# A change to a kernel

A Trainium2 kernel in Tile for eight cores. Each change is traced through the code before it is run; then its result is given, and at the end why.

## The inputs

From the reference program:

~~~python
kernel_name = 'mk_recurrent_d1_jaxref_r8_e57d2d'
~~~

The reference program's inputs, by name, type and shape, before any split over the cores:

~~~text
L0_attn_x: bfloat16 [1, 1024, 256]
L0_attn_Wq: bfloat16 [256, 256]
L0_attn_Wk: bfloat16 [256, 256]
L0_attn_Wv: bfloat16 [256, 256]
L0_attn_Wo: bfloat16 [256, 256]
L0_attn_lambda_q1: bfloat16 [16]
L0_attn_lambda_k1: bfloat16 [16]
L0_attn_lambda_q2: bfloat16 [16]
L0_attn_lambda_k2: bfloat16 [16]
L0_attn_g: bfloat16 [32]
L0_ffn_gate_w: bfloat16 [16, 256]
L0_ffn_expert_bias: bfloat16 [16]
L0_ffn_w1: bfloat16 [16, 256, 176]
L0_ffn_w2: bfloat16 [16, 176, 256]
L0_ffn_w3: bfloat16 [16, 256, 176]
L0_ffn_sw1: bfloat16 [256, 352]
L0_ffn_sw2: bfloat16 [352, 256]
L0_ffn_sw3: bfloat16 [256, 352]
~~~

## The kernel

This version passes the check below.

~~~python
import math
import concourse.bass as bass
from concourse import mybir
F32 = mybir.dt.float32
BF = mybir.dt.bfloat16
ALU = mybir.AluOpType
ACTF = mybir.ActivationFunctionType
AX = mybir.AxisListType
ET = mybir.EngineType
LAMBDA_INIT = 0.8 - 0.6 * math.exp(-0.3 * 12)
EPS = 1e-5
NEG = -1.0e30
GROUPS = [list(range(8))]
def input_shard_spec():
    return {"L0_attn_x": (None, ("core_a", "core_b", "hbm"), None)}
def kernel(tc, ins, outs):
    nc = tc.nc
    out = outs[0]
    ins = {k: v[tuple(slice(None) for _ in v.shape)] for k, v in ins.items()}
    x = ins["L0_attn_x"]
    V, A, T, G, S = nc.vector, nc.scalar, nc.tensor, nc.gpsimd, nc.sync
    with (
        tc.sbuf_pool(name="sb", bufs=1) as sb,
        tc.psum_pool(name="ps", bufs=1) as ps,
        tc.manual_schedule(engines={ET.PE, ET.Activation, ET.DVE, ET.Pool, ET.SP}),
    ):
        def tile(shape, dt, name, **kw):
            return sb.tile(shape, dt, name=name, **kw)
        def sm(name, dt=F32, n=512):
            return ps.tile([128, n], dt, tag="sm", bufs=3, name=name)
        def after(inst, dep, why):
            tc.add_manual_dep(inst.ins, dep.ins.name,
                              mybir.DependencyInfo(mybir.DependencyClass.Sync, mybir.DependencyReason.DATA),
                              reason=why)
        xo = tile([128, 256], BF, "xo")
        wq = tile([128, 2, 256], BF, "wq")
        wk = tile([128, 2, 256], BF, "wk")
        wv = tile([128, 2, 256], BF, "wv")
        gw = tile([16, 256], BF, "gw")
        biasb = tile([128, 16], BF, "biasb")
        w1 = tile([128, 16, 2, 176], BF, "w1")
        w3 = tile([128, 16, 2, 176], BF, "w3")
        sw1 = tile([128, 2, 352], BF, "sw1")
        sw3 = tile([128, 2, 352], BF, "sw3")
        w2 = tile([128, 22, 256], BF, "w2")
        sw2 = tile([128, 3, 256], BF, "sw2")
        wo = tile([128, 2, 256], BF, "wo")
        lamv = tile([128, 4, 16], BF, "lamv")
        gv = tile([128, 1], BF, "gv")
        ident = tile([128, 128], BF, "ident")
        ones = tile([128, 128], BF, "ones")
        epsc = tile([128, 1], F32, "epsc")
        expo = tile([128, 8], F32, "expo")
        warm = tile([128, 512], BF, "warm")
        srcQ = tile([128, 4, 128], BF, "srcQ")
        srcK = tile([128, 4, 128], BF, "srcK")
        srcV = tile([128, 8, 33], BF, "srcV")
        qa = tile([64, 8, 128], BF, "qa")
        ka = tile([64, 8, 128], BF, "ka")
        vA = tile([128, 8, 33], BF, "vA")
        os_ = tile([128, 8, 32], BF, "os_")
        orx = tile([128, 8, 32], BF, "orx")
        hb = tile([128, 25 * 128], BF, "hb")
        def pk(name, e=None):
            s = ins[name] if e is None else ins[name][e]
            if e is None:
                return s.rearrange("(p k) c -> p k c", k=2)
            return s.rearrange("e (p k) c -> p e k c", k=2)
        A.dma_start(out=wk[:], in_=pk("L0_attn_Wk"))
        S.dma_start(out=xo[:], in_=x[0])
        S.dma_start(out=wq[:], in_=pk("L0_attn_Wq"))
        A.dma_start(out=wv[:], in_=pk("L0_attn_Wv"))
        S.dma_start(out=gw[:], in_=ins["L0_ffn_gate_w"])
        S.dma_start(out=biasb[:], in_=ins["L0_ffn_expert_bias"].partition_broadcast(128))
        def load_pair(g):
            e = slice(2 * g, 2 * g + 2)
            return (S.dma_start(out=w1[:, e], in_=pk("L0_ffn_w1", e)),
                    S.dma_start(out=w3[:, e], in_=pk("L0_ffn_w3", e)))
        for g in range(3):
            load_pair(g)
        V.memset(warm[:], 0.0)
        V.memset(epsc[:], EPS)
        V.memset(expo[:], -0.5)
        V.memset(srcK[:], 1.0)
        V.memset(srcV[:], 1.0)
        V.memset(hb[:, 3168:3200], 0.0)
        G.memset(ident[:], 0.0)
        G.affine_select(out=ident[:], in_=ident[:], compare_op=ALU.not_equal, fill=1.0,
                        base=0, pattern=[[-1, 128]], channel_multiplier=1)
        G.memset(ones[:], 1.0)
        pw = ps.tile([128, 1024], F32, tag="sp", bufs=2, name="pw")
        for i in range(7):
            T.matmul(pw[:, 0:512], lhsT=warm[:, 0:128], rhs=warm[:], start=True, stop=True)
        with tc.collective(replica_groups=GROUPS, shared_outs=[qa[:], ka[:], vA[:]], sems=3) as cc:
            st = tile([128, 6], F32, "st")
            mv = tile([128, 2], F32, "mv")
            rstd = tile([128, 1], F32, "rstd")
            xn = tile([128, 256], BF, "xn")
            xoT = tile([128, 2, 128], BF, "xoT")
            xrT = tile([128, 2, 128], BF, "xrT")
            gT = tile([128, 2, 16], BF, "gT")
            wqp = tile([128, 2, 2, 128], BF, "wqp")
            wkp = tile([128, 2, 2, 128], BF, "wkp")
            for k in range(2):
                G.tensor_copy(wkp[:, k].rearrange("p s (h d) -> p s h d", h=8),
                              wk[:, k].rearrange("p (h s d) -> p s h d", h=8, s=2))
                A.copy(wqp[:, k].rearrange("p s (h d) -> p s h d", h=8),
                       wq[:, k].rearrange("p (h s d) -> p s h d", h=8, s=2))
            prt = sm("prt", BF, 1024)
            for k in range(2):
                T.transpose(prt[:, 128 * k : 128 * k + 128], xo[:, k::2], ident[:])
            V.bn_stats(out=st[:], in_=xo[:])
            V.bn_aggr(out=mv[:], in_=st[:])
            A.activation(rstd[:], mv[:, 1:2], ACTF.Sqrt, bias=epsc[:])
            V.reciprocal(rstd[:], rstd[:])
            V.tensor_scalar(out=xn[:], in0=xo[:], scalar1=mv[:, 0:1], scalar2=rstd[:],
                            op0=ALU.subtract, op1=ALU.mult)
            A.copy(xrT[:], prt[:, 0:256].rearrange("p (k t) -> p k t", k=2))
            pt = sm("pt", BF, 1024)
            for k in range(2):
                T.transpose(pt[:, 128 * k : 128 * k + 128], xn[:, k::2], ident[:])
            V.tensor_copy(xoT[:], pt[:, 0:256].rearrange("p (k t) -> p k t", k=2))
            pqk = ps.tile([128, 1024], F32, tag="sp", bufs=2, name="pqk")
            for i, w in ((2, wkp), (3, wkp), (0, wqp), (1, wqp)):
                o0 = 512 * (i // 2) + 128 * (i % 2)
                for k in range(2):
                    T.matmul(pqk[:, o0 : o0 + 128], lhsT=w[:, k, i % 2, :],
                             rhs=xoT[:, k, :], start=(k == 0), stop=(k == 1))
            pv = sm("pv")
            for k in range(2):
                T.matmul(pv[:, 0:256], lhsT=xoT[:, k, :], rhs=wv[:, k, :], start=(k == 0), stop=(k == 1))
            qv = srcQ[:].rearrange("p (s z) t -> p z s t", z=2)
            kv = srcK[:].rearrange("p (s z) t -> p z s t", z=2)
            kcp = V.tensor_copy(kv[:, 0], pqk[:, 512:768].rearrange("p (s t) -> p s t", s=2))
            A.copy(qv[:, 0], pqk[:, 0:256].rearrange("p (s t) -> p s t", s=2))
            for s in range(2):
                V.scalar_tensor_tensor(out=srcQ[:, 2 * s + 1, :], in0=srcK[:, 2 * s, :], scalar=-1.0,
                                       in1=pqk[:, 128 * s : 128 * s + 128], op0=ALU.mult, op1=ALU.mult)
            A.copy(srcV[:, :, 0:32], pv[:, 0:256].rearrange("p (h d) -> p h d", h=8))
            pat = "R (S a) c t -> S (c a) R t"
            ik = cc.remote_dma_broadcast_einops(ka[:], srcK[:], remote_sem=cc.sems[0], rearrange=pat)
            iq = cc.remote_dma_broadcast_einops(qa[:], srcQ[:], remote_sem=cc.sems[1], rearrange=pat)
            iv = cc.remote_dma_broadcast_einops(vA[:], srcV[:], remote_sem=cc.sems[2], rearrange="R p S f -> S p R f")
            cc.wait_inc(cc.sems[0], ik, acquire=[ka[:]])
            cc.wait_inc(cc.sems[1], iq, acquire=[qa[:]])
            cc.wait_inc(cc.sems[2], iv, acquire=[vA[:]])
        first = True
        for g in range(3, 8):
            d = load_pair(g)
            if first:
                after(d[0], kcp, "weights behind the exchange")
                first = False
        S.dma_start(out=sw1[:], in_=pk("L0_ffn_sw1"))
        S.dma_start(out=sw3[:], in_=pk("L0_ffn_sw3"))
        w2f = ins["L0_ffn_w2"].rearrange("e h d -> (e h) d").rearrange("(k p) d -> p k d", p=128)
        S.dma_start(out=w2[:, 0:8], in_=w2f[:, 0:8])
        S.dma_start(out=w2[:, 8:16], in_=w2f[:, 8:16])
        S.dma_start(out=w2[:, 16:22], in_=w2f[:, 16:22])
        S.dma_start(out=sw2[:, 0:2], in_=ins["L0_ffn_sw2"][0:256].rearrange("(k p) d -> p k d", p=128))
        S.dma_start(out=sw2[0:96, 2], in_=ins["L0_ffn_sw2"][256:352])
        S.dma_start(out=wo[:], in_=ins["L0_attn_Wo"].rearrange("(k p) c -> p k c", p=128))
        for i, n in enumerate(("q1", "k1", "q2", "k2")):
            G.dma_start(out=lamv[:, i, :], in_=ins["L0_attn_lambda_" + n].partition_broadcast(128))
        for i in range(4):
            G.dma_start(out=gv[32 * i : 32 * i + 32, :], in_=ins["L0_attn_g"].unsqueeze(1))
        pg = sm("pg", BF, 1024)
        for k in range(2):
            T.transpose(pg[:, 16 * k : 16 * k + 16], gw[:, k::2], ident[0:16, 0:16])
        V.tensor_copy(gT[:], pg[:, 0:32].rearrange("p (k e) -> p k e", k=2))
        pl = sm("pl")
        for k in range(2):
            T.matmul(pl[:, 0:16], lhsT=xrT[:, k, :], rhs=gT[:, k, :], start=(k == 0), stop=(k == 1))
        for k in range(2):
            T.matmul(pl[:, 16:32], lhsT=ones[:], rhs=gT[:, k, :], start=(k == 0), stop=(k == 1))
        gsum = tile([128, 16], F32, "gsum")
        lg = tile([128, 16], F32, "lg")
        hr = tile([128, 1], F32, "hr")
        sc = tile([128, 16], F32, "sc")
        sel = tile([128, 16], F32, "sel")
        gs = tile([128, 8], F32, "gs")
        m8 = tile([128, 8], F32, "m8")
        gm = tile([128, 4], F32, "gm")
        mk = tile([128, 16], F32, "mk")
        m8b = tile([128, 8], F32, "m8b")
        cw = tile([128, 16], F32, "cw")
        cs_ = tile([128, 1], F32, "cs_")
        V.memset(gs[:], NEG)
        V.tensor_scalar(out=hr[:], in0=rstd[:], scalar1=0.5, scalar2=None, op0=ALU.mult)
        V.tensor_scalar(out=gsum[:], in0=pl[:, 16:32], scalar1=mv[:, 0:1], scalar2=None, op0=ALU.mult)
        V.tensor_tensor(out=lg[:], in0=pl[:, 0:16], in1=gsum[:], op=ALU.subtract)
        A.activation(sc[:], lg[:], ACTF.Tanh, scale=hr[:])
        V.tensor_scalar(out=sc[:], in0=sc[:], scalar1=0.5, scalar2=0.5, op0=ALU.mult, op1=ALU.add)
        V.tensor_add(sel[:], sc[:], biasb[:])
        V.tensor_reduce(out=gs[:, 0:4], in_=sel[:].rearrange("p (g e) -> p g e", g=4), axis=AX.X, op=ALU.max)
        V.max(out=m8[:], in_=gs[:])
        V.tensor_scalar(out=gm[:], in0=gs[:, 0:4], scalar1=m8[:, 1:2], scalar2=None, op0=ALU.is_ge)
        V.tensor_scalar(out=gm[:], in0=gm[:], scalar1=-1.0, scalar2=1.0e30, op0=ALU.add, op1=ALU.mult)
        V.tensor_tensor(out=mk[:].rearrange("p (g e) -> p g e", g=4), in0=sel[:].rearrange("p (g e) -> p g e", g=4),
                        in1=gm[:].unsqueeze(2).to_broadcast([128, 4, 4]), op=ALU.add)
        V.max(out=m8b[:], in_=mk[:])
        V.scalar_tensor_tensor(out=cw[:], in0=mk[:], scalar=m8b[:, 3:4], in1=sc[:], op0=ALU.is_ge, op1=ALU.mult,
                               accum_out=cs_[:])
        V.reciprocal(cs_[:], cs_[:])
        V.tensor_scalar(out=cw[:], in0=cw[:], scalar1=cs_[:], scalar2=0.5, op0=ALU.mult, op1=ALU.mult)
        def ffn_group(g):
            pa = sm("pa")
            pb = sm("pb")
            for k in range(2):
                for pp, w, sw in ((pa, w1, sw1), (pb, w3, sw3)):
                    rhs = w[:, 2 * g : 2 * g + 2, k, :] if g < 8 else sw[:, k, :]
                    o_ = pp[:, 0:352].rearrange("p (a b) -> p a b", a=2) if g < 8 else pp[:, 0:352]
                    T.matmul(o_, lhsT=xoT[:, k, :], rhs=rhs, start=(k == 0), stop=(k == 1))
            th = tile([128, 352], BF, "th", tag="th", bufs=3)
            u = tile([128, 352], BF, "u", tag="u", bufs=3)
            A.activation(th[:], pa[:, 0:352], ACTF.Tanh, scale=0.5)
            V.scalar_tensor_tensor(out=u[:], in0=th[:], scalar=1.0, in1=pa[:, 0:352], op0=ALU.add, op1=ALU.mult)
            hs = hb[:, 352 * g : 352 * g + 352]
            if g < 8:
                for e in range(2):
                    c = slice(176 * e, 176 * e + 176)
                    V.scalar_tensor_tensor(out=hs[:, c], in0=u[:, c], scalar=cw[:, 2 * g + e : 2 * g + e + 1],
                                           in1=pb[:, c], op0=ALU.mult, op1=ALU.mult)
            else:
                V.scalar_tensor_tensor(out=hs, in0=u[:], scalar=0.5, in1=pb[:, 0:352], op0=ALU.mult, op1=ALU.mult)
        for g in range(3):
            ffn_group(g)
        lm = tile([128, 2, 16], F32, "lm")
        ls = tile([128, 2, 1], F32, "ls")
        nlam = tile([128, 1], F32, "nlam")
        gsc = tile([128, 1], F32, "gsc")
        wos = tile([128, 2, 256], BF, "wos")
        def lam_part():
            lv = lamv[:].rearrange("p (a b) d -> p a b d", b=2)
            V.tensor_mul(lm[:], lv[:, :, 0, :], lv[:, :, 1, :])
            V.tensor_reduce(out=ls[:], in_=lm[:], axis=AX.X, op=ALU.add)
            A.activation(ls[:], ls[:], ACTF.Exp)
            V.tensor_scalar(out=nlam[:], in0=ls[:, 1, :], scalar1=ls[:, 0, :], scalar2=-LAMBDA_INIT,
                            op0=ALU.subtract, op1=ALU.add)
            V.tensor_scalar(out=gsc[:], in0=gv[:], scalar1=0.5 * (1.0 - LAMBDA_INIT), scalar2=None, op0=ALU.mult)
        units = []
        for q in range(4):
            units.append((q, q))
            units += [(q, i) for i in range(q)]
        SP, P, O = {}, {}, {}
        def scores(u):
            q, i = units[u]
            sp = ps.tile([128, 2, 512], F32, tag="sp", bufs=2, name="sp")
            SP[u] = sp
            for b in range(2):
                kb = 2 * i + b
                t0, n = (2 * q, 256) if not (q == i and b == 1) else (2 * q + 1, 128)
                for s in range(2):
                    r = slice(32 * s, 32 * s + 32)
                    T.matmul(sp[:, s, 256 * b : 256 * b + n], lhsT=ka[r, kb, :],
                             rhs=qa[r, t0 : t0 + n // 128, :], start=True, stop=True, skip_group_check=True)
        def expo_(u):
            q, i = units[u]
            p = tile([128, 2, 512], BF, "P", tag="P", bufs=3)
            P[u] = p
            w = 384 if q == i else 512
            A.activation(p[:, :, 0:w], SP[u][:, :, 0:w], ACTF.Exp, scale=0.25)
            if q == i:
                d = p[:].rearrange("p s (b c) -> p s b c", b=2)[:, :, :, 0:128]
                G.affine_select(out=d, in_=d, compare_op=ALU.is_ge, fill=0.0, base=0,
                                pattern=[[0, 2], [0, 2], [1, 128]], channel_multiplier=-1)
        def pvmul(u):
            q, i = units[u]
            if i == q:
                O[q] = ps.tile([128, 2, 2, 33], F32, tag="O", bufs=1, name="O")
            first = i == q
            last_i = q - 1 if q > 0 else q
            todo = [(s, b, j) for s in range(2) for b in range(2) for j in range(2) if not (i == q and b == 1 and j == 0)]
            for n, (s, b, j) in enumerate(todo):
                c = 256 * b + 128 * (j if not (i == q and b == 1) else 0)
                T.matmul(O[q][:, j, s, :], lhsT=P[u][:, s, c : c + 128], rhs=vA[:, 2 * i + b, :],
                         start=(first and n == 0), stop=(i == last_i and n == len(todo) - 1), skip_group_check=True)
        def post(q):
            o = O[q]
            rl = tile([128, 2, 2, 1], F32, "rl", tag="rl", bufs=2)
            on = tile([128, 2, 2, 32], F32, "on", tag="on", bufs=2)
            od = tile([128, 2, 32], F32, "od", tag="od", bufs=2)
            sq = tile([128, 2, 32], F32, "sq", tag="sq", bufs=2)
            ms = tile([128, 2], F32, "ms", tag="ms", bufs=2)
            V.reciprocal(rl[:], o[:, :, :, 32:33])
            V.tensor_tensor(out=on[:].rearrange("p a b c -> p (a b) c"), in0=o[:, :, :, 0:32].rearrange("p a b c -> p (a b) c"),
                            in1=rl[:].rearrange("p a b c -> p (a b) c").to_broadcast([128, 4, 32]), op=ALU.mult)
            V.scalar_tensor_tensor(out=od[:], in0=on[:, :, 1, :], scalar=nlam[:], in1=on[:, :, 0, :], op0=ALU.mult, op1=ALU.add)
            V.tensor_mul(sq[:], od[:], od[:])
            V.tensor_reduce(out=ms[:], in_=sq[:], axis=AX.X, op=ALU.add)
            G.tensor_scalar(out=ms[:], in0=ms[:], scalar1=1.0 / 32, scalar2=EPS, op0=ALU.mult, op1=ALU.add)
            G.tensor_tensor(out=ms[:], in0=ms[:], in1=expo[:, 0:2], op=ALU.pow)
            return od, ms
        def post2(q, od, ms):
            V.tensor_tensor(out=os_[:, 2 * q : 2 * q + 2, :], in0=od[:],
                            in1=ms[:].unsqueeze(2).to_broadcast([128, 2, 32]), op=ALU.mult)
        hT = tile([128, 25, 128], BF, "hT")
        def htrans(k0, k1, eng):
            p3 = sm("pt3", BF, 1024)
            for k in range(k0, k1):
                T.transpose(p3[:, 128 * (k - k0) : 128 * (k - k0) + 128], hb[:, 128 * k : 128 * k + 128], ident[:])
            d = hT[:, k0:k1, :]
            s = p3[:, 0 : 128 * (k1 - k0)].rearrange("p (k t) -> p k t", t=128)
            (V.tensor_copy if eng is V else A.copy)(d, s)
        with tc.collective(replica_groups=GROUPS, shared_outs=[orx[:]], sems=1) as cc:
            scores(0)
            scores(1)
            sched = {2: 3, 3: 4, 4: 5, 5: 6, 6: 7, 7: 8}
            pend = None
            for u in range(10):
                q, i = units[u]
                expo_(u)
                if u == 0:
                    lam_part()
                if u in sched:
                    ffn_group(sched[u])
                if u + 2 < 10:
                    scores(u + 2)
                pvmul(u)
                if u in (0, 2, 5, 9):
                    pend = (q, *post(q))
                    if u == 9:
                        post2(*pend)
                        pend = None
                elif pend is not None:
                    post2(*pend)
                    pend = None
                if u == 6:
                    htrans(0, 8, V)
                if u == 8:
                    htrans(8, 16, V)
            (recv,) = cc.sems
            inc = cc.remote_dma_broadcast_einops(orx[:], os_[:], remote_sem=recv, rearrange="R p S f -> S p R f")
            cc.wait_inc(recv, inc, acquire=[orx[:]])
        htrans(16, 25, V) if False else None
        htrans(16, 22, A)
        htrans(22, 25, V)
        py = ps.tile([128, 512], F32, tag="sp", bufs=2, name="py")
        for k in range(25):
            if k < 22:
                T.matmul(py[:, 0:256], lhsT=hT[:, k, :], rhs=w2[:, k, :], start=(k == 0), stop=False)
            else:
                m = 128 if k < 24 else 96
                T.matmul(py[:, 0:256], lhsT=hT[0:m, k, :], rhs=sw2[0:m, k - 22, :], start=False, stop=(k == 24))
        tg = tile([128, 256], F32, "tg")
        gg = tile([128, 256], F32, "gg")
        V.tensor_scalar(out=wos[:], in0=wo[:], scalar1=gsc[:], scalar2=None, op0=ALU.mult)
        A.activation(tg[:], py[:, 0:256], ACTF.Tanh, scale=0.5)
        V.scalar_tensor_tensor(out=gg[:], in0=tg[:], scalar=1.0, in1=py[:, 0:256], op0=ALU.add, op1=ALU.mult)
        every = tile([128, 8, 256], BF, "every")
        with tc.collective(replica_groups=GROUPS, shared_outs=[every[:]], sems=1) as cc:
            po = sm("po", BF, 1024)
            of = orx[:].rearrange("p r f -> p (r f)")
            oT = tile([128, 2, 128], BF, "oT")
            for k in range(2):
                T.transpose(po[:, 128 * k : 128 * k + 128], of[:, 128 * k : 128 * k + 128], ident[:])
            V.tensor_copy(oT[:], po[:, 0:256].rearrange("p (k t) -> p k t", k=2))
            psx = ps.tile([128, 512], F32, tag="sp", bufs=2, name="psx")
            for k in range(2):
                T.matmul(psx[:, 0:256], lhsT=oT[:, k, :], rhs=wos[:, k, :], start=(k == 0), stop=(k == 1))
            fin = tile([128, 256], BF, "fin")
            sg = tile([128, 256], F32, "sg")
            V.tensor_tensor(out=sg[:], in0=psx[:, 0:256], in1=gg[:], op=ALU.mult)
            V.tensor_add(fin[:], sg[:], xo[:])
            (recv,) = cc.sems
            inc = cc.remote_dma_broadcast_einops(every[:], fin[:], remote_sem=recv, repeat="R p f -> S p R f")
            cc.wait_inc(recv, inc, acquire=[every[:]])
        orow = out[0].rearrange("(r p) d -> p r d", p=128)
        S.dma_start(out=orow, in_=every[:])
~~~

## The check

Each version is built for the chip and then run in the instruction-level simulator with its race detector on. The run must end, and the outputs must be finite and agree with the reference within bounds. A version can fail by a data race, a semaphore race, a deadlock, NaN or inf, wrong values, a read of memory that it has not written, or a refusal by the build. The simulator fills memory that was never written with NaN and refuses most reads of bytes that still belong to an earlier tile. Tile gives a tile its slot at its first write; tiles of one tag take their slots in the order in which the code first writes them, while other ready work may be reordered; a deadlock over slots is found when the kernel is built.

## Change 1, to the kernel above

~~~diff
--- before.py
+++ after.py
@@ -38,11 +38,16 @@
         wv = tile([128, 2, 256], BF, "wv")
         gw = tile([16, 256], BF, "gw")
         biasb = tile([128, 16], BF, "biasb")
-        w1 = tile([128, 16, 2, 176], BF, "w1")
-        w3 = tile([128, 16, 2, 176], BF, "w3")
-        sw1 = tile([128, 2, 352], BF, "sw1")
-        sw3 = tile([128, 2, 352], BF, "sw3")
-        w2 = tile([128, 22, 256], BF, "w2")
+        w1 = tile([128, 5648], BF, "w1")
+        w3 = tile([128, 5648], BF, "w3")
+        sw1 = tile([128, 736], BF, "sw1")
+        sw3 = tile([128, 736], BF, "sw3")
+        w2b = tile([128, 16, 256], BF, "w2b")
+        w2s = tile([128, 8, 256], BF, "w2s")
+        cwb = tile([128, 16], BF, "cwb")
+        cwT = tile([16, 128], BF, "cwT")
+        CW = tile([128, 16, 128], BF, "CW")
+        cwd = tc.dram_tile([16, 128], BF, name="cwd")
         sw2 = tile([128, 3, 256], BF, "sw2")
         wo = tile([128, 2, 256], BF, "wo")
         lamv = tile([128, 4, 16], BF, "lamv")
@@ -60,7 +65,7 @@
         vA = tile([128, 8, 33], BF, "vA")
         os_ = tile([128, 8, 32], BF, "os_")
         orx = tile([128, 8, 32], BF, "orx")
-        hb = tile([128, 25 * 128], BF, "hb")
+        hT = tile([128, 27, 128], BF, "hT")
         def pk(name, e=None):
             s = ins[name] if e is None else ins[name][e]
             if e is None:
@@ -72,18 +77,25 @@
         A.dma_start(out=wv[:], in_=pk("L0_attn_Wv"))
         S.dma_start(out=gw[:], in_=ins["L0_ffn_gate_w"])
         S.dma_start(out=biasb[:], in_=ins["L0_ffn_expert_bias"].partition_broadcast(128))
-        def load_pair(g):
-            e = slice(2 * g, 2 * g + 2)
-            return (S.dma_start(out=w1[:, e], in_=pk("L0_ffn_w1", e)),
-                    S.dma_start(out=w3[:, e], in_=pk("L0_ffn_w3", e)))
-        for g in range(3):
-            load_pair(g)
+        def load4(g):
+            e = slice(4 * g, 4 * g + 4)
+            r = []
+            for t, n in ((w1, "L0_ffn_w1"), (w3, "L0_ffn_w3")):
+                r.append(S.dma_start(out=t[:, 1408 * g : 1408 * g + 1408].rearrange("p (e k c) -> p e k c", e=4, k=2),
+                                     in_=pk(n, e)))
+            return r
+        load4(0)
         V.memset(warm[:], 0.0)
         V.memset(epsc[:], EPS)
         V.memset(expo[:], -0.5)
+        sqs = [tile([128, 2, 33], F32, f"sq{i}") for i in range(2)]
+        for t in sqs:
+            V.memset(t[:, :, 32:33], 32.0 * EPS)
         V.memset(srcK[:], 1.0)
         V.memset(srcV[:], 1.0)
-        V.memset(hb[:, 3168:3200], 0.0)
+        for t, o in ((w1, 5632), (w3, 5632), (sw1, 704), (sw3, 704)):
+            V.memset(t[:, o:], 0.0)
+        V.memset(w2s[:].rearrange("p a b -> p (a b)").bitcast(F32), 0.0)
         G.memset(ident[:], 0.0)
         G.affine_select(out=ident[:], in_=ident[:], compare_op=ALU.not_equal, fill=1.0,
                         base=0, pattern=[[-1, 128]], channel_multiplier=1)
@@ -101,11 +113,11 @@
             gT = tile([128, 2, 16], BF, "gT")
             wqp = tile([128, 2, 2, 128], BF, "wqp")
             wkp = tile([128, 2, 2, 128], BF, "wkp")
+            junk = tile([128, 1], F32, "junk")
+            A.activation(junk[:], epsc[:], ACTF.Sqrt, bias=epsc[:])
             for k in range(2):
                 G.tensor_copy(wkp[:, k].rearrange("p s (h d) -> p s h d", h=8),
                               wk[:, k].rearrange("p (h s d) -> p s h d", h=8, s=2))
-                A.copy(wqp[:, k].rearrange("p s (h d) -> p s h d", h=8),
-                       wq[:, k].rearrange("p (h s d) -> p s h d", h=8, s=2))
             prt = sm("prt", BF, 1024)
             for k in range(2):
                 T.transpose(prt[:, 128 * k : 128 * k + 128], xo[:, k::2], ident[:])
@@ -113,9 +125,13 @@
             V.bn_aggr(out=mv[:], in_=st[:])
             A.activation(rstd[:], mv[:, 1:2], ACTF.Sqrt, bias=epsc[:])
             V.reciprocal(rstd[:], rstd[:])
+            for k in range(2):
+                A.copy(wqp[:, k].rearrange("p s (h d) -> p s h d", h=8),
+                       wq[:, k].rearrange("p (h s d) -> p s h d", h=8, s=2))
             V.tensor_scalar(out=xn[:], in0=xo[:], scalar1=mv[:, 0:1], scalar2=rstd[:],
                             op0=ALU.subtract, op1=ALU.mult)
             A.copy(xrT[:], prt[:, 0:256].rearrange("p (k t) -> p k t", k=2))
+            A.activation(junk[:], epsc[:], ACTF.Exp)
             pt = sm("pt", BF, 1024)
             for k in range(2):
                 T.transpose(pt[:, 128 * k : 128 * k + 128], xn[:, k::2], ident[:])
@@ -144,25 +160,8 @@
             cc.wait_inc(cc.sems[0], ik, acquire=[ka[:]])
             cc.wait_inc(cc.sems[1], iq, acquire=[qa[:]])
             cc.wait_inc(cc.sems[2], iv, acquire=[vA[:]])
-        first = True
-        for g in range(3, 8):
-            d = load_pair(g)
-            if first:
-                after(d[0], kcp, "weights behind the exchange")
-                first = False
-        S.dma_start(out=sw1[:], in_=pk("L0_ffn_sw1"))
-        S.dma_start(out=sw3[:], in_=pk("L0_ffn_sw3"))
-        w2f = ins["L0_ffn_w2"].rearrange("e h d -> (e h) d").rearrange("(k p) d -> p k d", p=128)
-        S.dma_start(out=w2[:, 0:8], in_=w2f[:, 0:8])
-        S.dma_start(out=w2[:, 8:16], in_=w2f[:, 8:16])
-        S.dma_start(out=w2[:, 16:22], in_=w2f[:, 16:22])
-        S.dma_start(out=sw2[:, 0:2], in_=ins["L0_ffn_sw2"][0:256].rearrange("(k p) d -> p k d", p=128))
-        S.dma_start(out=sw2[0:96, 2], in_=ins["L0_ffn_sw2"][256:352])
-        S.dma_start(out=wo[:], in_=ins["L0_attn_Wo"].rearrange("(k p) c -> p k c", p=128))
-        for i, n in enumerate(("q1", "k1", "q2", "k2")):
-            G.dma_start(out=lamv[:, i, :], in_=ins["L0_attn_lambda_" + n].partition_broadcast(128))
-        for i in range(4):
-            G.dma_start(out=gv[32 * i : 32 * i + 32, :], in_=ins["L0_attn_g"].unsqueeze(1))
+        after(load4(1)[0], kcp, "weights behind the exchange")
+        load4(2)
         pg = sm("pg", BF, 1024)
         for k in range(2):
             T.transpose(pg[:, 16 * k : 16 * k + 16], gw[:, k::2], ident[0:16, 0:16])
@@ -201,29 +200,75 @@
         V.scalar_tensor_tensor(out=cw[:], in0=mk[:], scalar=m8b[:, 3:4], in1=sc[:], op0=ALU.is_ge, op1=ALU.mult,
                                accum_out=cs_[:])
         V.reciprocal(cs_[:], cs_[:])
-        V.tensor_scalar(out=cw[:], in0=cw[:], scalar1=cs_[:], scalar2=0.5, op0=ALU.mult, op1=ALU.mult)
-        def ffn_group(g):
+        V.tensor_scalar(out=cwb[:], in0=cw[:], scalar1=cs_[:], scalar2=0.5, op0=ALU.mult, op1=ALU.mult)
+        PA, U = {}, {}
+        CH = {g: (4 * g, 4) for g in range(4)}
+        CH.update({4: (16, 4), 5: (20, 4), 6: (24, 3)})
+        def ffn_mm(g):
             pa = sm("pa")
             pb = sm("pb")
-            for k in range(2):
-                for pp, w, sw in ((pa, w1, sw1), (pb, w3, sw3)):
-                    rhs = w[:, 2 * g : 2 * g + 2, k, :] if g < 8 else sw[:, k, :]
-                    o_ = pp[:, 0:352].rearrange("p (a b) -> p a b", a=2) if g < 8 else pp[:, 0:352]
-                    T.matmul(o_, lhsT=xoT[:, k, :], rhs=rhs, start=(k == 0), stop=(k == 1))
-            th = tile([128, 352], BF, "th", tag="th", bufs=3)
-            u = tile([128, 352], BF, "u", tag="u", bufs=3)
-            A.activation(th[:], pa[:, 0:352], ACTF.Tanh, scale=0.5)
-            V.scalar_tensor_tensor(out=u[:], in0=th[:], scalar=1.0, in1=pa[:, 0:352], op0=ALU.add, op1=ALU.mult)
-            hs = hb[:, 352 * g : 352 * g + 352]
-            if g < 8:
-                for e in range(2):
-                    c = slice(176 * e, 176 * e + 176)
-                    V.scalar_tensor_tensor(out=hs[:, c], in0=u[:, c], scalar=cw[:, 2 * g + e : 2 * g + e + 1],
-                                           in1=pb[:, c], op0=ALU.mult, op1=ALU.mult)
+            PA[g] = (pa, pb)
+            for pp, w, sw in ((pa, w1, sw1), (pb, w3, sw3)):
+                for c in range(CH[g][1]):
+                    cs = slice(128 * c, 128 * c + 128)
+                    parts = [(0, 128)] if g not in (4, 5) else [(0, 64), (64, 64)]
+                    for n, (p0, m) in enumerate(parts):
+                        for k in range(2):
+                            if g < 4:
+                                lhsT = w[:, 352 * (4 * g + c) + 176 * k :][:, 0:128]
+                            elif g < 6:
+                                lhsT = w[:, 352 * (8 * (g - 4) + 2 * c + n) + 176 * k + 128 :][:, 0:64]
+                            else:
+                                lhsT = sw[:, 352 * k + 128 * c :][:, 0:128]
+                            T.matmul(pp[p0 : p0 + m, cs], lhsT=lhsT, rhs=xoT[:, k, :], start=(k == 0), stop=(k == 1))
+        def ffn_act(g):
+            n = 128 * CH[g][1]
+            pa, pb = PA[g]
+            th = tile([128, 512], BF, "th", tag="th", bufs=3)
+            U[g] = th
+            A.activation(th[:, 0:n], pa[:, 0:n], ACTF.Tanh, scale=0.5)
+        def ffn_dve(g):
+            c0, nc_ = CH[g]
+            n = 128 * nc_
+            pa, pb = PA[g]
+            u = tile([128, 512], BF, "u", tag="u", bufs=3)
+            V.scalar_tensor_tensor(out=u[:, 0:n], in0=U[g][:, 0:n], scalar=1.0, in1=pa[:, 0:n], op0=ALU.add, op1=ALU.mult)
+            h = hT[:, c0 : c0 + nc_, :].rearrange("p k t -> p (k t)")
+            if g < 6:
+                V.tensor_tensor(out=h, in0=u[:, 0:n], in1=pb[:, 0:n], op=ALU.mult)
             else:
-                V.scalar_tensor_tensor(out=hs, in0=u[:], scalar=0.5, in1=pb[:, 0:352], op0=ALU.mult, op1=ALU.mult)
-        for g in range(3):
-            ffn_group(g)
+                V.scalar_tensor_tensor(out=h, in0=u[:, 0:n], scalar=0.5, in1=pb[:, 0:n], op0=ALU.mult, op1=ALU.mult)
+        def ffn_gate(g):
+            c0, nc_ = CH[g]
+            if g < 4:
+                h = hT[:, c0 : c0 + 4, :]
+                G.tensor_tensor(out=h, in0=h, in1=CW[:, c0 : c0 + 4, :], op=ALU.mult)
+            else:
+                for n in range(2):
+                    r = slice(64 * n, 64 * n + 64)
+                    h = hT[r, c0 : c0 + 4, :]
+                    G.tensor_tensor(out=h, in0=h, in1=CW[r, 8 * (g - 4) + n : 8 * (g - 4) + 8 : 2, :], op=ALU.mult)
+        pct = sm("pct", BF, 1024)
+        T.transpose(pct[0:16, 0:128], cwb[:], ident[:])
+        V.tensor_copy(cwT[:], pct[0:16, 0:128])
+        S.dma_start(out=cwd[:], in_=cwT[:])
+        load4(3)
+        S.dma_start(out=CW[:].rearrange("p e t -> p (e t)"),
+                    in_=cwd[:].rearrange("e t -> (e t)").partition_broadcast(128))
+        for i, n in enumerate(("q1", "k1", "q2", "k2")):
+            S.dma_start(out=lamv[:, i, :], in_=ins["L0_attn_lambda_" + n].partition_broadcast(128))
+        for t, n in ((sw1, "L0_ffn_sw1"), (sw3, "L0_ffn_sw3")):
+            S.dma_start(out=t[:, 0:704].rearrange("p (k c) -> p k c", k=2), in_=pk(n))
+        w2i = ins["L0_ffn_w2"]
+        for e in (0, 8):
+            S.dma_start(out=w2b[:, e : e + 8], in_=w2i[e : e + 8, 0:128].rearrange("e p d -> p e d"))
+        for n in range(2):
+            S.dma_start(out=w2s[64 * n : 64 * n + 48], in_=w2i[n::2, 128:176].rearrange("e p d -> p e d"))
+        S.dma_start(out=sw2[:, 0:2], in_=ins["L0_ffn_sw2"][0:256].rearrange("(k p) d -> p k d", p=128))
+        S.dma_start(out=sw2[0:96, 2], in_=ins["L0_ffn_sw2"][256:352])
+        S.dma_start(out=wo[:], in_=ins["L0_attn_Wo"].rearrange("(k p) c -> p k c", p=128))
+        for i in range(4):
+            S.dma_start(out=gv[32 * i : 32 * i + 32, :], in_=ins["L0_attn_g"].unsqueeze(1))
         lm = tile([128, 2, 16], F32, "lm")
         ls = tile([128, 2, 1], F32, "ls")
         nlam = tile([128, 1], F32, "nlam")
@@ -236,7 +281,7 @@
             A.activation(ls[:], ls[:], ACTF.Exp)
             V.tensor_scalar(out=nlam[:], in0=ls[:, 1, :], scalar1=ls[:, 0, :], scalar2=-LAMBDA_INIT,
                             op0=ALU.subtract, op1=ALU.add)
-            V.tensor_scalar(out=gsc[:], in0=gv[:], scalar1=0.5 * (1.0 - LAMBDA_INIT), scalar2=None, op0=ALU.mult)
+            V.tensor_scalar(out=gsc[:], in0=gv[:], scalar1=0.5 * math.sqrt(32.0) * (1.0 - LAMBDA_INIT), scalar2=None, op0=ALU.mult)
         units = []
         for q in range(4):
             units.append((q, q))
@@ -279,68 +324,59 @@
             rl = tile([128, 2, 2, 1], F32, "rl", tag="rl", bufs=2)
             on = tile([128, 2, 2, 32], F32, "on", tag="on", bufs=2)
             od = tile([128, 2, 32], F32, "od", tag="od", bufs=2)
-            sq = tile([128, 2, 32], F32, "sq", tag="sq", bufs=2)
+            sq = sqs[q % 2]
             ms = tile([128, 2], F32, "ms", tag="ms", bufs=2)
             V.reciprocal(rl[:], o[:, :, :, 32:33])
             V.tensor_tensor(out=on[:].rearrange("p a b c -> p (a b) c"), in0=o[:, :, :, 0:32].rearrange("p a b c -> p (a b) c"),
                             in1=rl[:].rearrange("p a b c -> p (a b) c").to_broadcast([128, 4, 32]), op=ALU.mult)
             V.scalar_tensor_tensor(out=od[:], in0=on[:, :, 1, :], scalar=nlam[:], in1=on[:, :, 0, :], op0=ALU.mult, op1=ALU.add)
-            V.tensor_mul(sq[:], od[:], od[:])
+            V.tensor_mul(sq[:, :, 0:32], od[:], od[:])
             V.tensor_reduce(out=ms[:], in_=sq[:], axis=AX.X, op=ALU.add)
-            G.tensor_scalar(out=ms[:], in0=ms[:], scalar1=1.0 / 32, scalar2=EPS, op0=ALU.mult, op1=ALU.add)
-            G.tensor_tensor(out=ms[:], in0=ms[:], in1=expo[:, 0:2], op=ALU.pow)
             return od, ms
         def post2(q, od, ms):
+            G.tensor_tensor(out=ms[:], in0=ms[:], in1=expo[:, 0:2], op=ALU.pow)
             V.tensor_tensor(out=os_[:, 2 * q : 2 * q + 2, :], in0=od[:],
                             in1=ms[:].unsqueeze(2).to_broadcast([128, 2, 32]), op=ALU.mult)
-        hT = tile([128, 25, 128], BF, "hT")
-        def htrans(k0, k1, eng):
-            p3 = sm("pt3", BF, 1024)
-            for k in range(k0, k1):
-                T.transpose(p3[:, 128 * (k - k0) : 128 * (k - k0) + 128], hb[:, 128 * k : 128 * k + 128], ident[:])
-            d = hT[:, k0:k1, :]
-            s = p3[:, 0 : 128 * (k1 - k0)].rearrange("p (k t) -> p k t", t=128)
-            (V.tensor_copy if eng is V else A.copy)(d, s)
         with tc.collective(replica_groups=GROUPS, shared_outs=[orx[:]], sems=1) as cc:
+            ffn_mm(0)
             scores(0)
             scores(1)
-            sched = {2: 3, 3: 4, 4: 5, 5: 6, 6: 7, 7: 8}
+            sched = {3: 1, 4: 4, 5: 2, 6: 3, 7: 5, 8: 6}
+            gates = {5: (0,), 6: (1,), 7: (4,), 8: (2, 3)}
             pend = None
             for u in range(10):
                 q, i = units[u]
                 expo_(u)
-                if u == 0:
+                g = 0 if u == 0 else sched.get(u - 1)
+                if u == 2:
                     lam_part()
-                if u in sched:
-                    ffn_group(sched[u])
+                if pend is not None:
+                    post2(*pend)
+                    pend = None
+                if g is not None:
+                    ffn_act(g)
+                    ffn_dve(g)
                 if u + 2 < 10:
                     scores(u + 2)
+                if u in sched:
+                    ffn_mm(sched[u])
                 pvmul(u)
                 if u in (0, 2, 5, 9):
                     pend = (q, *post(q))
                     if u == 9:
                         post2(*pend)
                         pend = None
-                elif pend is not None:
-                    post2(*pend)
-                    pend = None
-                if u == 6:
-                    htrans(0, 8, V)
-                if u == 8:
-                    htrans(8, 16, V)
+                for g in gates.get(u, ()):
+                    ffn_gate(g)
             (recv,) = cc.sems
             inc = cc.remote_dma_broadcast_einops(orx[:], os_[:], remote_sem=recv, rearrange="R p S f -> S p R f")
+            ffn_gate(5)
+            py = sm("py")
+            for n, k in enumerate([0, 1, 2, 3, 4, 5, 6, 7, 16, 17, 18, 19, 8, 9, 10, 11, 12, 13, 14, 15, 24, 25, 26, 20, 21, 22, 23]):
+                m = 128 if k != 26 else 96
+                r = w2b[:, k, :] if k < 16 else (w2s[:, k - 16, :] if k < 24 else sw2[0:m, k - 24, :])
+                T.matmul(py[:, 0:256], lhsT=hT[0:m, k, :], rhs=r, start=(n == 0), stop=(n == 26))
             cc.wait_inc(recv, inc, acquire=[orx[:]])
-        htrans(16, 25, V) if False else None
-        htrans(16, 22, A)
-        htrans(22, 25, V)
-        py = ps.tile([128, 512], F32, tag="sp", bufs=2, name="py")
-        for k in range(25):
-            if k < 22:
-                T.matmul(py[:, 0:256], lhsT=hT[:, k, :], rhs=w2[:, k, :], start=(k == 0), stop=False)
-            else:
-                m = 128 if k < 24 else 96
-                T.matmul(py[:, 0:256], lhsT=hT[0:m, k, :], rhs=sw2[0:m, k - 22, :], start=False, stop=(k == 24))
         tg = tile([128, 256], F32, "tg")
         gg = tile([128, 256], F32, "gg")
         V.tensor_scalar(out=wos[:], in0=wo[:], scalar1=gsc[:], scalar2=None, op0=ALU.mult)
~~~

### Trace

1. Hunks in order.
 - Tiles: `w1`/`w3` become flat [128, 5648] and `sw1`/`sw3` [128, 736]. `w2` splits into `w2b` and `w2s`. New are `cwb`, `cwT`, `CW` and the DRAM tile `cwd`. `hb` goes and `hT` is [128, 27, 128].
 - Loads: `load4` moves four experts at once. `sqs` are two fixed [128, 2, 33] tiles. New memsets cover the weight tails and `w2s`.
 - Collective 1: `junk` activations are added and the `wqp` copies move.
 - After it: `load4(1)` carries the dependency on `kcp`, and the other loads move later.
 - FFN: `ffn_mm`, `ffn_act`, `ffn_dve` and `ffn_gate` replace `ffn_group`. A transpose, a DRAM store and a broadcast produce `CW`.
 - Attention: `gsc` gains sqrt(32); `post` loses its two G instructions and `post2` gains the pow.
 - Unit loop: `sched` has new values, `gates` is new, `lam_part` moves from `u == 0` to `u == 2`, and `htrans` goes.
 - Tail: `py` takes tag `sm` and sums 27 chunks inside collective 2.

2. Weight slices. For g < 4 the offset is 352*(4g+c)+176k, width 128. g=0, c=0, k=0 gives 0..128; g=3, c=3, k=1 gives 5456..5584. For g 4 and 5, the first slice is 128..192 and the last starts at 352*15+176+128 = 5584 and ends at 5648, exactly the tile's end. The last 16 columns are zeroed by `V.memset(t[:, o:], 0.0)` with o=5632. Middle slices run 16 columns into the next k half or the next expert, all of which `load4(0..3)` writes. The `sw` slice for k=1, c=2 is 608..736, and 704..736 is zeroed. Every byte has an earlier writer.

3. Do the 16 surplus rows spoil the sum? In `w2s`, rows 48..63 and 112..127 keep the zeros of the bitcast memset (2048 bf16 become 1024 F32), because the DMA writes `64*n : 64*n+48`. Finite junk times zero adds nothing. Chunk 26 reads only `hT[0:96]`. Those two places are clean.

4. PSUM flags. `pa` is 512 F32, one bank, filled by four 128-column groups (three for group 6). Each group runs start at k=0 and stop at k=1 before the next begins. A later start clears bits over the bank, as the Trainium skill's PSUM page says, but the finished sums keep their data. The 64-row pieces start at partitions 0 and 64, which are legal column tiles, and their groups also finish one after the other. Banks: `sm` 3, `sp` 2×2, `O` 1, total 8.

5. Can the three `sm` slots lock? First writes run `prt, pt, pv, pg, pl, pct, pa0, pb0`, then `pa1, pb1` at u=3. `ffn_act(0)` and `ffn_dve(0)` run at u=0, so both old slots are free. At u=4 group 1 is read before `ffn_mm(4)`; `pb4` waits for a slot whose readers are already queued. At u=8 group 5 is read before `ffn_mm(6)`, and at u=9 group 6 is read, before `py` is written. No cycle appears.

6. Gates against their inputs. dve(0) is at u=0 and gate 0 at u=5; dve(1) u=4, gate u=6; dve(4) u=5, gate u=7; dve(2) u=6 and dve(3) u=7, gates u=8; dve(5) u=8, gate after the loop. The stride `8*(g-4)+n : 8*(g-4)+8 : 2` picks 0,2,4,6 for g=4, n=0 and 9,11,13,15 for g=5, n=1, four experts, matching [64, 4, 128]. All operands are in SBUF, so GpSimd may take them.

7. Is `CW[p, e, t]` the right weight? `cwT` is `cwb` transposed, experts on partitions, stored to `cwd` and read flat as e*128+t for every partition. `cwb` carries 0.5 and `u` is twice the silu, so the scale is right. The store and the read share a DRAM tile; the dependency has to come from the tracker, since DMA queue order would not order the data. Nothing printed defeats the tracking.

8. The norm: the reduce now covers 32 squares plus 32*EPS in column 32, which is 32(mean+EPS). The power -0.5 gives the old value over sqrt(32), and `gsc` restores it. `sqs[q % 2]` is rewritten only in columns 0..32, so the constant survives.

9. Who writes `nlam` before its first reader? The tile is declared before `lam_part` and written only there, by `V.tensor_scalar(out=nlam[:], ...)`. The new loop holds `if u == 2: lam_part()`. The reader is in `post`: `V.scalar_tensor_tensor(out=od[:], in0=on[:, :, 1, :], scalar=nlam[:], ...)`. `post` is called under `if u in (0, 2, 5, 9)`.

10. The trips by hand. `units` starts (0,0), (1,1), (1,0), (2,2). At u=0: `expo_(0)`, no `lam_part`, `pend` is None, act and dve of group 0, `scores(2)`, `pvmul(0)`, then `post(0)`, which issues the read of `nlam`. At u=1, `post2` of q=0 runs. At u=2, `lam_part` makes the first write of `nlam`, and `post(1)` then reads a valid value. The later posts at 5 and 9 are fine.

11. Could a memset, the scheduler or a dependency put the write first? No other line writes `nlam`; the memset list holds `warm`, `epsc`, `expo`, the `sqs` columns, `srcK`, `srcV`, the tails, `w2s` and `gs`. A read that precedes the write in the code depends on no writer; the later write would even have to wait for this read. DVE is a manually scheduled engine and takes the instructions in code order. So at `post(0)` the scalar operand covers 4 bytes per partition that were never written, in a tile that has no slot yet.

12. Remaining places: `gsc`, also from `lam_part`, is first read by `wos` after collective 2, so it is written in time. `ls` and `lm` are used only inside `lam_part`. `tg` reads `py` after its 27th matmul.

13. Weighing: the weight slices, slots, flags, gates and norm hold. The premature read of `nlam` happens on every schedule, at the first attention unit. It would be met as a read of unwritten memory, before any NaN could travel through `os_` to an output. A refusal by the build over a tile read before its first write is the less likely form of the same fault. The forecast is an unwritten read.

Verdict before the run: it reads memory that it has not written, or goes out of bounds (chance of passing: 3 in 100).

### Result

The version read memory that it had not written, or went out of bounds.

~~~text
concourse.bass_interp.WorkerFailure: Worker process crashed during simulation: 1 (exit code 1), 2 (exit code 1), 3 (exit code 1), 4 (exit code 1), 5 (exit code 1), 7 (exit code 1), 8 (exit code 1)
Worker 1 raised RuntimeError: Attempt to read data for sbuf tensor nlam_295 (id: 65) accessed memory that's uninitialized
(The other workers' errors are in this exception's `raised`, and on stderr.)
~~~

## Trying a fix

Steps 9 to 11 found it: worker 1's uninitialized `nlam_295` is `nlam`, read by `post(0)` at `u == 0`, while `if u == 2:` delays `lam_part()`, its only writer. The repair must write `nlam` before `post(0)`, so `lam_part()` returns to the first trip.

~~~diff
--- before.py
+++ after.py
@@ -349,5 +349,5 @@
                 expo_(u)
                 g = 0 if u == 0 else sched.get(u - 1)
-                if u == 2:
+                if u == 0:
                     lam_part()
                 if pend is not None:
~~~

`lam_part()` now writes `nlam` and `gsc` before `post(0)` in code order. Vector and Scalar work waits for `lamv` and `gv`, but those loads depend on nothing that the unit loop produces, so no cycle arises. No space or slot is added. The remaining risk is a fault hidden behind the early stop, perhaps in the DRAM round trip of `cwd` or the split column groups; both appear sound by count. Chance of passing: 87 in 100.

The patched version passed the check.

The run confirms that `lam_part()` at `u == 0` cures the fault and that the checks find no second one; the patched version was not run on a chip. The patch gives up the later call. Of its two outputs, only `nlam` has to precede `post(0)`: the `gsc` line could stand later, before `wos`, so that Vector would not wait for `gv` on the first trip.

## Why change 1 failed

The rule comes from the code and the message: a Vector operand such as `nlam` needs a writer ahead of its first reader, since Tile by itself makes no read depend on a writer that follows it in the code. The kernel before the change was protected by calling `lam_part()` in the first trip, ahead of `post(q)`. A chip would be harmed too (not run). The `q = 0` part of `os_` would be computed with whatever bytes lie there, without an error, and then broadcast.

The trace in hindsight. The forecast was right. Steps 9 and 10 decided it.

Step 11 has one incomplete list. "the memset list holds `warm`, `epsc`, `expo`, the `sqs` columns, `srcK`, `srcV`, the tails, `w2s` and `gs`" omits `ident` and `ones`; neither memset writes `nlam`, so the conclusion stands.

The result settles step 13's doubt between a build refusal and a simulated read: the build went through. Step 7 rested on the unseen tracker for `cwd`; the patched version keeps that store and read, and the simulator accepted them. The slot walk of step 5 stands there too.

To carry over. When a helper that writes a tile is moved later in the code, for example to a later trip of an unrolled loop, list the places where each of its outputs is read and confirm that the write stands ahead of the first one in code order.
